# A change to a kernel

A Trainium2 kernel in raw Bass. Each change is traced through the code before it is run; then its result is given, and at the end why.

## The inputs

The reference program's inputs, by name, type and shape:

~~~text
x: float32 [4, 256, 128]
ctx_1024: float32 [4, 1601, 128]
L0_attn_Wq: float32 [128, 128]
L0_attn_Wk: float32 [128, 128]
L0_attn_Wv: float32 [128, 128]
L0_attn_Wb: float32 [4, 128]
L0_attn_conv_q: float32 [128, 4]
L0_attn_conv_k: float32 [128, 4]
L0_attn_conv_v: float32 [128, 4]
L0_attn_fir_s: float32 [4, 32, 3]
L0_attn_fir_m: float32 [4, 32, 15]
L0_attn_fir_l: float32 [4, 32, 63]
L0_attn_gate_w: float32 [4, 5, 128]
L0_attn_gate_b: float32 [4, 5]
L0_attn_log_temp: float32 [4, 1]
L0_attn_eps_param: float32 [4, 1]
L0_attn_norm_w: float32 [32]
L0_attn_Wo: float32 [128, 128]
L0_xattn_w_cq: float32 [128]
L0_xattn_b_cq: float32 []
L0_xattn_w_c: float32 [128]
L0_xattn_b_c: float32 []
L0_xattn_w_q: float32 [128]
L0_xattn_b_q: float32 []
L0_xattn_W_l: float32 [128, 512]
L0_xattn_b_l: float32 [128]
L0_ffn_gamma: float32 [128]
L0_ffn_beta: float32 [128]
L0_ffn_Wg: float32 [8, 128]
L0_ffn_bg: float32 [8]
L0_ffn_W1: float32 [8, 512, 128]
L0_ffn_b1: float32 [8, 512]
L0_ffn_W2: float32 [8, 128, 512]
L0_ffn_b2: float32 [8, 128]
L1_attn_w_qkv: float32 [128, 384]
L1_attn_b_qkv: float32 [384]
L1_attn_w_out: float32 [128, 128]
L1_attn_b_out: float32 [128]
L1_xattn_g_norm: float32 [128]
L1_xattn_null_kv: float32 [2, 64]
L1_xattn_Wq: float32 [128, 1024]
L1_xattn_Wkv: float32 [128, 2048]
L1_xattn_q_scale: float32 [64]
L1_xattn_k_scale: float32 [64]
L1_xattn_Wout: float32 [1024, 128]
L1_xattn_g_out: float32 [128]
L1_ffn_gate_w: float32 [128, 24]
L1_ffn_gate_b: float32 [24]
L1_ffn_w1: float32 [24, 128, 512]
L1_ffn_b1: float32 [24, 512]
L1_ffn_w2: float32 [24, 512, 128]
L1_ffn_b2: float32 [24, 128]
L2_attn_W_disp: float32 [128, 256]
L2_attn_W_val: float32 [128, 128]
L2_attn_rel_pos_emb: float32 [64, 16]
L2_attn_W_strain: float32 [16, 16]
L2_attn_W_pos: float32 [16, 16]
L2_attn_W_bond: float32 [16, 1]
L2_attn_W_dmg: float32 [16, 16]
L2_attn_b_dmg: float32 [16]
L2_attn_W_dmg_out: float32 [16, 1]
L2_attn_b_dmg_out: float32 [1]
L2_attn_W_cproj: float32 [128, 128]
L2_xattn_Wq: float32 [128, 128]
L2_xattn_bq: float32 [128]
L2_xattn_Wk: float32 [128, 128]
L2_xattn_bk: float32 [128]
L2_xattn_Wv: float32 [128, 128]
L2_xattn_bv: float32 [128]
L2_xattn_Wo: float32 [128, 128]
L2_xattn_bo: float32 [128]
L2_ffn_Wqkv: float32 [6, 128, 3072]
L2_ffn_q_scale: float32 [6, 64]
L2_ffn_k_scale: float32 [6, 64]
L2_ffn_Wo: float32 [6, 1024, 128]
L2_ffn_ln_g: float32 [6, 128]
L2_ffn_ln_b: float32 [6, 128]
L2_ffn_W1: float32 [6, 128, 682]
L2_ffn_b1: float32 [6, 682]
L2_ffn_W2: float32 [6, 341, 128]
L2_ffn_b2: float32 [6, 128]
L3_attn_Wr: float32 [128, 128]
L3_attn_Wk: float32 [128, 128]
L3_attn_Wv: float32 [128, 128]
L3_attn_Ww: float32 [128, 128]
L3_attn_Wo: float32 [128, 128]
L3_xattn_Wq1: float32 [16, 128, 8]
L3_xattn_bq1: float32 [16, 8]
L3_xattn_Wk1: float32 [16, 128, 8]
L3_xattn_bk1: float32 [16, 8]
L3_xattn_Wv1: float32 [16, 128, 8]
L3_xattn_bv1: float32 [16, 8]
L3_xattn_Wo1: float32 [128, 128]
L3_xattn_bo1: float32 [128]
L3_xattn_Wq2: float32 [16, 128, 8]
L3_xattn_bq2: float32 [16, 8]
L3_xattn_Wk2: float32 [16, 128, 8]
L3_xattn_bk2: float32 [16, 8]
L3_xattn_Wv2: float32 [16, 128, 8]
L3_xattn_bv2: float32 [16, 8]
L3_xattn_Wo2: float32 [128, 128]
L3_xattn_bo2: float32 [128]
L3_ffn_w_up: float32 [512, 128]
L3_ffn_w_down: float32 [128, 512]
~~~

## The kernel

This version passes the check below. Parts that the changes do not touch are left out, as marked.

~~~python
from contextlib import ExitStack
import numpy as np
import concourse.bass as bass
from concourse import mybir
F32 = mybir.dt.float32
U32 = mybir.dt.uint32
ALU = mybir.AluOpType
ACT = mybir.ActivationFunctionType
AX = mybir.AxisListType
P = 128
B = 4
T = 256
D = 128
NT = B * T // P
TB = T // P
S = 1601
BANK = 512
class Counter:
    def __init__(self, place, name, per=1, ahead=0):
        self.sem = place.semaphore(name)
        self.per, self.ahead = per, ahead
    def nth(self, n, it=0):
        return it * self.per + (n + self.ahead)
# ... lines 24 to 34 left out
    def sbuf(self, name, shape, dt=F32):
        return self.ctx.enter_context(self.nc.sbuf_tensor(f"{self.name}_{name}", shape, dt))
# ... lines 37 to 41 left out
    def counter(self, name, per=1, ahead=0):
        return Counter(self, name, per, ahead)
class Model:
    def __init__(self, nc, ctx, dram):
        place = Place(nc, ctx, "model")
        self.nc, self.dram, self.place = nc, dram, place
# ... lines 48 to 57 left out
    def sbuf(self, name, shape, dt=F32):
        return self.ctx.enter_context(self.m.nc.sbuf_tensor(f"{self.name}_{name}", shape, dt))
    def counter(self, name):
        return self.m.place.counter(f"{self.name}_{name}")
# ... lines 62 to 66 left out
        place = Place(nc, ctx, "load")
# ... lines 68 to 91 left out
def post_norm(m, early, last=False):
# ... lines 93 to 96 left out
        place = Place(nc, ctx, "norm")
# ... lines 98 to 100 left out
        shift = place.sbuf("shift", [P, NT])
# ... lines 102 to 180 left out
        place = Place(nc, ctx, "rows")
# ... lines 182 to 227 left out
CH = T // 32
# ... lines 229 to 251 left out
FIRS = ((0, 3), (1, 15), (5, 63))
FIR_SETS = 21
def delta_project(m, early, kT, kqT, vbT, gates, total):
    nc = m.nc
    H = 4
    Q, K, V, BETA = 0, 1, 2, 3
    with ExitStack() as ctx:
        place = Place(nc, ctx, "proj")
# ... lines 260 to 286 left out
        made = place.counter("made")
# ... lines 288 to 310 left out
        at = {V: ps[0][:, 0:2, :], K: ps[0][:, 2:4, :], Q: ps[1][:, 0:2, :], BETA: ps[1][:, 2:4, :]}
# ... lines 312 to 420 left out
        def _(pool):
# ... lines 422 to 426 left out
            N = FIR_SETS * 4
# ... lines 428 to 525 left out
def delta_inverse(m, kT, kqT, vbT, u, k, wT, attnT):
    nc = m.nc
    H = 4
    LEVELS = 5
    with ExitStack() as ctx:
        place = Place(nc, ctx, "tiles")
# ... lines 532 to 535 left out
        inv = place.sbuf("inv", [P, CH, P])
# ... lines 537 to 539 left out
        vb = place.sbuf("vb", [P, CH, P])
# ... lines 541 to 664 left out
def delta_scan(m, kqT, k, u, wT, attnT, gates, total):
    nc = m.nc
    H = 4
    with ExitStack() as ctx:
        place = Place(nc, ctx, "scan")
# ... lines 670 to 705 left out
        def _(pe):
            for c in range(CH):
                if c:
# ... lines 709 to 715 left out
                    for h in range(H):
                        for b in range(B):
                            on, to = slice(32 * h, 32 * h + 32), slice(32 * b, 32 * b + 32)
                            pe.matmul(ps_s[to, h, 32 + 32 * c:64 + 32 * c], kqT[on, c, 1, b, :], state[on, b, :], start=True, stop=True,
                                      skip_group_check=True)
# ... lines 721 to 762 left out
        def _(dve):
# ... lines 764 to 776 left out
            later = delta[:, 1:, :].rearrange("p c (h d) -> p c h d", d=32)
# ... lines 778 to 797 left out
NORM_RANGE = float(2 ** 20)
KC = -(-S // P)
# ... lines 800 to 805 left out
    for to, source in loads:
# ... lines 807 to 810 left out
def context_attention(m, early, QT, OT, neg_max, scale=1.0, choose=0, w=None, cols=None, out_bias=None, wq=None):
# ... lines 812 to 836 left out
    with ExitStack() as ctx:
        place = Place(nc, ctx, "context")
        keys, w_in, first_in = early.keys, early.w_in, early.first_in
        rows = place.sbuf("rows", [P, 2, KC, D + 1])
        KT = place.sbuf("KT", [P, 2, S]) if choose else keys
        probs = place.sbuf("probs", [P, 2, S])
        rest = place.sbuf("rest", [P, 2, S]) if choose else None
        top = place.sbuf("top", [P, 4, 8])
        PT = place.sbuf("PT", [P, 2, KC, P])
        O = place.sbuf("O", [P, 2, D])
        inv = place.sbuf("inv", [P, NT])
# ... lines 848 to 856 left out
        made = [place.counter(f"made{k}") for k in range(2)]
# ... lines 858 to 860 left out
        probs_ready = place.counter("probs_ready")
# ... lines 862 to 871 left out
        def full(engine, e):
            r = rank[e]
            engine.wait_ge(made[r % 2].sem, made[r % 2].nth(r // 2 + 1))
            return ps_r[:, r % 2, :]
# ... lines 876 to 1040 left out
def bidaf(m, early):
    nc = m.nc
    with ExitStack() as outer:
        keep = Place(nc, outer, "bidaf")
        QT = keep.sbuf("QT", [P, B * T])
# ... lines 1046 to 1048 left out
        context_attention(m, early, QT, c2qT, neg_max, wq=early.wq)
# ... lines 1050 to 1159 left out
    early.before = early.sbuf("before", [P, P])
    early.below = early.sbuf("below", [P, E, E])
    early.own = early.sbuf("own", [P, 1])
# ... lines 1163 to 1181 left out
def moe(m, early, name, E, normed):
    nc = m.nc
    F = 512
    FC = F // P
    HALVES = B * T // BANK
    PAIRS = 2 * B * T
# ... lines 1188 to 1195 left out
    with ExitStack() as ctx:
        place = Place(nc, ctx, "moe")
# ... lines 1198 to 1203 left out
        number, before, below, own, spare, home = early.number, early.before, early.below, early.own, early.spare, early.home
# ... lines 1205 to 1208 left out
        at = place.sbuf("at", [P, NT, 8], U32)
        atf = place.sbuf("atf", [P, NT, 8])
        gate = place.sbuf("gate", [P, NT, 2])
        first = place.sbuf("first", [P, NT, E])
# ... lines 1213 to 1215 left out
        slot = place.sbuf("slot", [P, NT, 2])
# ... lines 1217 to 1491 left out
        def _(pe):
# ... lines 1493 to 1531 left out
            def up(t):
# ... lines 1533 to 1536 left out
                for c in range(FC):
                    mm = pe.matmul(ps_h[:, t % 2, c * P:(c + 1) * P], w[:, t % WEIGHTS, c * P:(c + 1) * P], xT[:, t % 2, :], start=True, stop=True,
                                   skip_group_check=True)
                mm.then_inc(h_made.sem, 1)
            def down(t):
# ... lines 1542 to 1570 left out
def early_narrow(m, early, a):
    H, G, K = 4, 4, a.keys
# ... lines 1573 to 1576 left out
    early.wo = early.sbuf("wo", [P, D])
# ... lines 1578 to 1598 left out
def narrow_attention(m, early, a, qsrc, result=None, following=None):
    nc = m.nc
    H, DH, G = 4, 8, 4
    K = a.keys
    real = K
    W = K + T
    KC = -(-K // P)
# ... lines 1606 to 1608 left out
    J = len(pairs)
    if a.context:
        pieces = [(0, 512), (512, 1024), (1024, 1536)]
        rest = (1536, K)
# ... lines 1613 to 1622 left out
    N = len(score_units)
    assert N == 4 * J
    LEAD = 12
# ... lines 1626 to 1629 left out
    def context_events():
# ... lines 1631 to 1639 left out
        def put(at, key, *e):
            later = [p for p in places if p >= at]
            events.append((later[0] if later and at > places[0] - 8 else at, key) + e)
        for s in range(STEPS):
            put(N * (s + 1) + 2, 6, "lift", s, 0)
            last = N * (s + 1) + LEAD + 4 * (J - 1) + 6
# ... lines 1646 to 1658 left out
    else:
        events = []
        for s in range(STEPS):
# ... lines 1662 to 1669 left out
            last = turned + 7
# ... lines 1671 to 1692 left out
    with ExitStack() as ctx:
        place = Place(nc, ctx, "narrow")
        qk, cols, wv, wo, rows = early.qk, early.cols, early.wv, early.wo, early.rows
# ... lines 1696 to 1709 left out
        inv = place.sbuf("inv", [P, TB, H])
        O = place.sbuf("O", [P, 2, TB, D])
        OT = place.sbuf("OT", [P, T])
# ... lines 1713 to 1729 left out
        probs_ready = place.counter("probs_ready")
# ... lines 1731 to 1765 left out
        def _(sp):
# ... lines 1767 to 1769 left out
            if following is not None:
# ... lines 1771 to 1773 left out
                for h in range(H):
                    for k in range(2):
                        sp.dma_start(following.KQ[32 * h + DH:32 * h + DH + 1, k, :, 0:S], m.dram["c_ones"]).then_inc(following.ones_in.sem, 16)
            if a.context:
                for b in range(B):
# ... lines 1779 to 1782 left out
                    for g in range(G):
                        for h in range(H):
                            at = DH * (H * g + h)
                            sp.dma_start(KQ[32 * h:32 * h + DH, b % 2, g, :], close[at:at + DH, :]).then_inc(KQ_in[b % 2].sem, 16)
# ... lines 1787 to 1803 left out
        def _(pe):
            pe.wait_ge(loaded.sem, loaded.nth(LOADS))
            for e in plan:
# ... lines 1807 to 1811 left out
                if kind == "project":
# ... lines 1813 to 1815 left out
                    if q:
                        mm = pe.matmul(bank[:, c1 - c0:c1 - c0 + T], qk[:, g % (G // SETS), 0:P], qsrc[:, b * T:(b + 1) * T], start=True, stop=True,
                                       skip_group_check=True)
                    mm.then_inc(made.sem, 1)
                elif kind == "value":
                    bank, made = wait_bank_s(pe, e)
                    c0, c1 = value_units[n]
                    for c in range(c0, c1):
                        lo, hi = chunk(c)
                        mm = pe.matmul(bank[0:hi - lo, (c - c0) * D:(c - c0 + 1) * D], xT[:, lo:hi], wv[:, :], start=True, stop=True,
                                       skip_group_check=True)
# ... lines 1827 to 1829 left out
                elif kind == "scores":
# ... lines 1831 to 1839 left out
                    if t is None:
                        at = 0
                        for u in range(TB):
                            lo, hi = rest if a.context else a.reach[u]
                            mm = pe.matmul(bank[:, at:at + hi - lo], Qh[:, u * P:(u + 1) * P], Kh[:, lo:hi], start=True, stop=True,
                                           skip_group_check=True)
# ... lines 1846 to 1869 left out
                elif kind == "times":
                    if n == 0 and g == 0:
                        last = ("value", s, len(value_units) - 1)
                        pe.wait_ge(s_taken.sem, s_taken.nth(s_rank[last] + 1))
# ... lines 1874 to 1876 left out
                    if a.masked:
                        pe.wait_ge(probs_ready.sem, probs_ready.nth(4 * (J * s + n + 1)))
# ... lines 1879 to 1903 left out
                elif kind == "final":
# ... lines 1905 to 1908 left out
                    else:
                        for t in range(TB):
                            mm = pe.matmul(bank[:, t * D:(t + 1) * D], OT[:, t * P:(t + 1) * P], wo[:, :], start=True, stop=True,
                                           skip_group_check=True)
                    mm.then_inc(made.sem, 1)
        @block.scalar
        def _(act):
# ... lines 1916 to 1918 left out
            for e in plan:
# ... lines 1920 to 1932 left out
                elif kind == "turned":
# ... lines 1934 to 1940 left out
                    if a.masked:
                        r = 4 * c + h
                        act.wait_ge(t_taken_dve.sem, t_taken_dve.nth(r + 1))
                        act.activation(probsT[:, c % PROBS, h, 0:wide], maskedT[:, r % 2, :, :].rearrange("p c q -> p (c q)")[:, 0:wide], ACT.Exp)\
                           .then_inc(probs_ready.sem, 1)
# ... lines 1946 to 1948 left out
                elif kind == "take":
# ... lines 1950 to 1952 left out
                    act.activation(OTx[:, :], ps_o[:, 0:T], ACT.Copy).then_inc(pv_taken.sem, 1)
        @block.vector
        def _(dve):
# ... lines 1956 to 1960 left out
            for e in plan:
# ... lines 1962 to 2003 left out
                elif kind == "turned" and a.masked:
# ... lines 2005 to 2007 left out
                    if r >= 2:
                        dve.wait_ge(probs_ready.sem, probs_ready.nth(r - 1))
# ... lines 2010 to 2021 left out
                elif kind == "gather":
                    bank = full_s(dve, e)
                    dve.tensor_copy(OT[:, :], bank[:, 0:T]).then_inc(s_taken.sem, 1)
# ... lines 2025 to 2043 left out
    early.wo = early.sbuf("wo", [P, 8, D])
    early.null = early.sbuf("null", [P, 2, 256])
    early.gains = early.sbuf("gains", [P, 2])
# ... lines 2047 to 2062 left out
        place = Place(nc, ctx, "cosine")
# ... lines 2064 to 2067 left out
def wide_attention(m, early, xnT):
    nc = m.nc
    K = S + 1
    KC = -(-K // P)
# ... lines 2072 to 2075 left out
    N = 4 * NS
# ... lines 2077 to 2132 left out
    with ExitStack() as ctx:
        place = Place(nc, ctx, "wide")
        wq, wk, wv, wo = early.wq, early.wk, early.wv, early.wo
        null, gains, source = early.null, early.gains, early.source
# ... lines 2137 to 2144 left out
        probs = place.sbuf("probs", [P, 2, 2, K])
# ... lines 2146 to 2150 left out
        OT = place.sbuf("OT", [P, 2, 4, P])
        divided = place.sbuf("divided", [P, 4, P])
# ... lines 2153 to 2161 left out
        made = [place.counter(f"made{i}") for i in range(RING)]
        taken_act = place.counter("taken_act")
        taken_dve = place.counter("taken_dve")
# ... lines 2165 to 2173 left out
        def wait_taken(engine, e):
            engine.wait_ge(taken_by(e).sem, taken_by(e).nth(side_rank[e]))
        def wait_made(engine, e):
            i = rank[e] % RING
            engine.wait_ge(made[i].sem, made[i].nth(rank[e] // RING + 1))
        def full(engine, e):
            i = rank[e] % RING
            engine.wait_ge(made[i].sem, made[i].nth(rank[e] // RING + 1))
            return ps[i], taken_by(e)
# ... lines 2183 to 2209 left out
        def _(pe):
            pe.wait_ge(cleared.sem, cleared.nth(2))
            pe.wait_ge(w_in.sem, w_in.nth(16 * 6))
            for e in plan:
                kind, n, i = e
                if kind in ("s1", "s2"):
                    s, pair, tile = n // 4, n % 4 // 2, n % 2
                    if n % 4 == 0 and kind == "s1":
                        wait_taken(pe, ("kt", s, KU - 1))
                        wait_taken(pe, ("qt", s, 0))
# ... lines 2220 to 2252 left out
                elif kind in ("k", "v"):
# ... lines 2254 to 2258 left out
                    for j, c in enumerate(chunks(i)):
# ... lines 2260 to 2263 left out
                        if ends:
                            mm = pe.matmul(out, m.ident[64:66, 0:rows], null[64:66, int(kind == "v"), :], start=False, stop=True,
                                           skip_group_check=True)
# ... lines 2267 to 2292 left out
                elif kind == "wo":
                    wait_taken(pe, ("inv", n, 0))
# ... lines 2295 to 2301 left out
        def _(act):
            act.preload_act_table_set("natural_log_exp_and_others")
            act.wait_ge(cleared.sem, cleared.nth(2))
            for e in plan:
                kind, n, i = e
                if kind in ("k", "q"):
# ... lines 2308 to 2310 left out
                    act.activation(raw[0:rows, u, 0:wide], bank[0:rows, 0:wide], ACT.Copy).then_inc(taken.sem, 1)
# ... lines 2312 to 2318 left out
                elif kind == "kt":
# ... lines 2320 to 2322 left out
                    act.activation(KQ[:, n % 2, :, 2 * i * P:2 * i * P + wide],
                                   bank[:, 0:2 * many * P].rearrange("p (a c) -> p a c", a=2)[:, :, 0:wide], ACT.Copy).then_inc(taken.sem, 1)
# ... lines 2325 to 2344 left out
                elif kind == "turn" and not by_dve(e):
                    to, src, taken = take_turn(act, e)
                    act.activation(to, src, ACT.Copy).then_inc(taken.sem, 1)
                elif kind == "take":
                    bank, taken = full(act, ("pv", n, 0))
                    if n % 4 == 0 and n >= 8:
                        wait_taken(act, ("inv", n // 4 - 2, 0))
                    act.activation(OT[:, n // 4 % 2, n % 4, :], bank[:, 0:P], ACT.Copy).then_inc(taken.sem, 1)
        @block.gpsimd
        def _(pool):
# ... lines 2355 to 2357 left out
            for e in plan:
# ... lines 2359 to 2368 left out
                elif kind == "scale":
# ... lines 2370 to 2373 left out
                    by = rn[0:rows, i, 0:wide // 64].rearrange("p (a o) -> p a o", o=1).broadcast_to([rows, wide // 64, 64])
                    pool.tensor_tensor(v, v, by, ALU.mult).then_inc(scaled.sem, 1)
# ... lines 2376 to 2455 left out
        place = Place(nc, ctx, "rows")
# ... lines 2457 to 2492 left out
        place = Place(nc, ctx, "normed")
# ... lines 2494 to 2549 left out
def peridynamic(m, early):
    nc = m.nc
    J = 64
    H = 16
    E = 16
    G = 2
# ... lines 2556 to 2574 left out
def peridynamic_project(m, early, moved, value, pos, mask, b_out):
    nc = m.nc
    G, J, PAD = 2, 64, 63
    with ExitStack() as ctx:
        place = Place(nc, ctx, "project")
# ... lines 2580 to 2630 left out
def peridynamic_bonds(m, moved, pos, b_dmg, logits, damage):
    nc = m.nc
    G, J, PAD, JB = 2, 64, 63, 16
# ... lines 2634 to 2645 left out
    def first(jb):
# ... lines 2647 to 2651 left out
    with ExitStack() as ctx:
        place = Place(nc, ctx, "bonds")
# ... lines 2654 to 2730 left out
        def _(pe):
            pe.wait_ge(out4_in.sem, out4_in.nth(16))
            for kind, i in plan:
                if kind == "unit":
# ... lines 2735 to 2739 left out
                    for k in range(2):
                        for half in range(2):
                            mm = pe.matmul(ps[32 * c:32 * c + 32, k, half, 0:2 * (T - t0)], out4[:, k, p, :],
                                           act_of[:, i % ACTS, k, 2 * half:2 * half + 2, t0:T], start=(p == 0), stop=(p == 3),
                                           skip_group_check=True)
# ... lines 2745 to 2753 left out
def peridynamic_gather(m, mask, b_out, weights, damage, value):
    nc = m.nc
    J, H, JB = 64, 16, 8
# ... lines 2757 to 2760 left out
    with ExitStack() as ctx:
        place = Place(nc, ctx, "gather")
# ... lines 2763 to 2796 left out
        def first(jb):
# ... lines 2798 to 2896 left out
        def _(act):
# ... lines 2898 to 2905 left out
            for t in range(HALF):
                act.wait_ge(shifted_dve.sem, shifted_dve.nth(t + 1))
                act.activation(weights[:, t, :, :], weights[:, t, :, :], ACT.Exp).then_inc(exp_ready.sem, 1)
                act.activation(damage[:, HALF + t, :, :], damage[:, HALF + t, :, :], ACT.Copy, scale=-10.0).then_inc(scaled.sem, 1)
# ... lines 2910 to 2950 left out
        def _(dve):
            def shift(t):
# ... lines 2953 to 3015 left out
def top_k_cross(m, early):
    with ExitStack() as ctx:
        place = Place(m.nc, ctx, "topk")
        QT = place.sbuf("QT", [P, B * T])
        OT = place.sbuf("OT", [P, B * T])
        neg_max = place.sbuf("neg_max", [P, NT])
        context_attention(m, early, QT, OT, neg_max, scale=D ** -0.5, choose=32, w=early.w, cols=early.cols, out_bias=early.out_bias)
WIN = 32
def early_local(m, early):
    DH, FC = 64, 3
# ... lines 3026 to 3028 left out
    early.wqkv = early.sbuf("wqkv", [P, 2, 3072])
    early.wo = early.sbuf("wo", [P, 2, 8, D])
    early.gains = early.sbuf("gains", [P, 2, 4, DH])
    early.up = early.sbuf("up", [P, 2, 2 * FP + 2 * FC + 3])
    early.down = early.sbuf("down", [P, 2, FC, D])
    early.tables_in = early.counter("tables_in")
    early.qkv_in = [early.counter(f"qkv_in{i}") for i in range(2)]
    early.gains_in = [early.counter(f"gains_in{i}") for i in range(2)]
    early.out_in = [early.counter(f"out_in{i}") for i in range(2)]
    early.gate_in = [early.counter(f"gate_in{i}") for i in range(2)]
# ... lines 3039 to 3044 left out
    early.load(early.gate_in[0], early.down[:, 0, :, :], m.dram["L2_ffn_down"][0, :, :, :])
def local_transformer(m, early):
    with ExitStack() as ctx:
        place = Place(m.nc, ctx, "layers")
# ... lines 3049 to 3051 left out
def local_layers(m, early, Z):
    nc = m.nc
    LAYERS = 6
    H, DH, PAIRS = 16, 64, 8
    SLOTS = 4
    ROUNDS = LAYERS * NT
    GROUPS = LAYERS * B
    FC = 3
    FP = FC * P
    BIAS = 2 * FP
# ... lines 3062 to 3075 stand in the diff
    OF_GROUP = ("xs", "gm", "ga", "gb", "gv", "gx", "gd", "sh")
    def exists(e):
        kind, n = e
        if kind == "table":
            return n < LAYERS
        if kind == "xs":
# ... lines 3082 to 3089 stand in the diff
    def last_round(g):
        return 2 * g + 1
    with ExitStack() as ctx:
        place = Place(nc, ctx, "local")
        xs = place.sbuf("xs", [P, B, WIN + T])
        KT = place.sbuf("KT", [P, 8, 2, WIN + T])
        factors, mask, wqkv, wo, gains, up, down = early.factors, early.mask, early.wqkv, early.wo, early.gains, early.up, early.down
        tables_in, qkv_in, gains_in, out_in, gate_in = early.tables_in, early.qkv_in, early.gains_in, early.out_in, early.gate_in
        eps = place.sbuf("eps", [P, 1])
        table = place.sbuf("table", [P, 2, TB, 4, DH])
        sq = place.sbuf("sq", [P, 2, H, DH])
        turn1 = place.sbuf("turn1", [P, 2, 2, H, DH])
# ... lines 3102 to 3114 stand in the diff
        squares = place.sbuf("squares", [P, T])
        rstd = place.sbuf("rstd", [P, T])
        gate = place.sbuf("gate", [P, FC, T])
        h = place.sbuf("h", [P, FC, T])
        ps = [place.psum(f"ps{i}", [P, 2, BANK]) for i in range(SLOTS)]
# ... lines 3120 to 3122 left out
        made = [place.counter(f"made{i}") for i in range(SLOTS)]
        taken_act = place.counter("taken_act")
        taken_dve = place.counter("taken_dve")
# ... lines 3126 to 3130 left out
        masked_ready = place.counter("masked_ready")
        lowered = place.counter("lowered")
        probs_ready = place.counter("probs_ready")
        shifted_ready = place.counter("shifted_ready")
        squares_ready = place.counter("squares_ready")
# ... lines 3136 to 3141 stand in the diff
            engine.wait_ge(made[r % SLOTS].sem, made[r % SLOTS].nth(r // SLOTS + 1))
        def full(engine, e):
            wait_made(engine, e)
            return ps[rank[e] % SLOTS]
        def wait_taken(engine, e):
            side = taken_dve if e[0] in BY_DVE else taken_act
            engine.wait_ge(side.sem, side.nth(side_rank[e]))
        def empty(pe, e):
            r = rank[e]
            if r >= SLOTS:
                wait_taken(pe, units[r - SLOTS])
# ... lines 3153 to 3179 stand in the diff
            for e in plan:
                kind, n = e
                if e not in rank:
                    continue
                l, b, u = n // NT, n % NT // TB, n % TB
# ... lines 3185 to 3187 left out
                if kind == "q":
                    if n % NT == 0:
                        wait_layer(pe, qkv_in, l)
                    if u == 0:
                        pe.wait_ge(xs_ready.sem, xs_ready.nth(2 if l == 0 else 2 + 2 * ((l - 1) * B + b + 1)))
                elif kind in ("qt", "kt"):
                    pe.wait_ge(rotated.sem, rotated.nth(2 * n + 1 + (kind == "qt")))
# ... lines 3195 to 3210 stand in the diff
                    pe.wait_ge(squares_ready.sem, squares_ready.nth(n + 1))
                elif kind == "ga":
                    if b == 0:
                        wait_layer(pe, gate_in, l, 2)
                    pe.wait_ge(xn_ready.sem, xn_ready.nth(n + 1))
                elif kind == "gd":
                    wait_taken(pe, ("gb", n))
                slot, ready = empty(pe, e)
                if kind in ("q", "k"):
                    at = (kind == "k") * H * DH
# ... lines 3221 to 3248 stand in the diff
                elif kind == "gm":
                    mm = pe.matmul(slot[:, 0, 0:T], m.ones[:, :], shifted[:, :], start=True, stop=True)
                elif kind == "gv":
                    mm = pe.matmul(slot[:, 0, 0:T], m.ones[:, :], squares[:, :], start=True, stop=True)
                elif kind in ("ga", "gb"):
                    for j, f in enumerate((0, 1) if kind == "ga" else (2,)):
                        for side in range(2):
                            mm = pe.matmul(slot[:, side, j * T:(j + 1) * T], up[:, i, side * FP + f * P:side * FP + (f + 1) * P], centred[:, :],
                                           start=True, stop=True, skip_group_check=True)
                elif kind == "gd":
                    for f in range(FC):
                        mm = pe.matmul(slot[:, 0, 0:T], down[:, i, f, :], h[:, f, :], start=(f == 0), stop=(f == FC - 1))
                mm.then_inc(ready.sem, 1)
        @block.scalar
        def _(act):
            act.preload_act_table_set("natural_log_exp_and_others")
            act.activation(xs[0:D // 2, :, WIN:], m.XT[0:D // 2, :].rearrange("p (b t) -> p b t", t=T), ACT.Copy).then_inc(xs_ready.sem, 1)
            act.wait_ge(cleared.sem, cleared.nth(1))
            for e in plan:
# ... lines 3268 to 3272 left out
                if kind in ("q", "k"):
                    slot = full(act, e)
# ... lines 3275 to 3277 left out
                elif kind == "root":
                    if ("ga", (n - 6) // 2) in rank and n % 2 == 0:
                        act.preload_act_table_set("natural_log_exp_and_others")
                    act.wait_ge(ss_ready.sem, ss_ready.nth(n + 1))
# ... lines 3282 to 3292 stand in the diff
                    slot = full(act, e)
                    if u == 0 and n >= 2 * TB:
                        wait_made(act, ("s", n - TB - 1))
# ... lines 3296 to 3309 stand in the diff
                    wait_taken(act, ("wo", last_round(n)))
                    act.activation(shifted[0:D // 2, :], Z[0:D // 2, tokens(n)], ACT.Copy).then_inc(shifted_ready.sem, 1)
                elif kind == "gv":
                    slot = full(act, e)
                    act.activation(rstd[:, :], slot[:, 0, 0:T], ACT.Ln, bias=eps[:, 0:1], scale=1.0 / D).then_inc(taken_act.sem, 1)
                    act.drain()
                    act.activation(rstd[:, :], rstd[:, :], ACT.Exp, scale=-0.5).then_inc(rstd_ready.sem, 1)
                elif kind in ("ga", "gb"):
                    if kind == "ga" and b == 0:
                        wait_layer(act, gate_in, l, 2)
                    slot = full(act, e)
                    for j, f in enumerate((0, 1) if kind == "ga" else (2,)):
                        a = act.activation(gate[:, f, :], slot[:, 1, j * T:(j + 1) * T], ACT.Gelu, bias=up[:, i, BIAS + FC + f:BIAS + FC + f + 1])
                    a.then_inc(gelu_ready.sem, 1)
                elif kind == "xs":
                    wait_taken(act, ("gd", n))
                    act.activation(xs[0:D // 2, b, WIN:], Z[0:D // 2, tokens(n)], ACT.Copy).then_inc(xs_ready.sem, 1)
        @block.gpsimd
        def _(pool):
# ... lines 3329 to 3334 stand in the diff
                if kind in ("q", "k"):
                    j = int(kind == "k")
                    wait_taken(pool, e)
                    pool.tensor_tensor(turn1[:, n % 2, j, :, :], turn1[:, n % 2, j, :, :], turn2[:, j, :, :], ALU.add)
                    if j:
                        pool.drain().then_inc(added.sem, 1)
                elif kind in ("root", "rest"):
                    j = int(kind == "root")
                    if j:
                        pool.wait_ge(root_ready.sem, root_ready.nth(n + 1))
                    v = turn1[:, n % 2, j, :, :]
                    by = ss[:, n % 2, j, :].rearrange("p (h o) -> p h o", o=1).broadcast_to([P, H, DH])
                    pool.tensor_tensor(v, v, by, ALU.mult).then_inc(rotated.sem, 1)
                elif kind == "s":
                    pool.wait_ge(masked_ready.sem, masked_ready.nth(n + 1))
                    v = masked[:, n % 2, :, :, :].rearrange("p h a d -> p (h a) d")
                    over = top[:, n % 2, :, :].rearrange("p h (a o) -> p (h a) o", o=1).broadcast_to([P, H, DH])
# ... lines 3352 to 3356 left out
        def _(dve):
            def make_table(l):
                wait_layer(dve, gains_in, l)
# ... lines 3360 to 3365 left out
            dve.tensor_copy(xs[D // 2:, :, WIN + 1:], m.XT[D // 2:, :].rearrange("p (b t) -> p b t", t=T)[:, :, 0:T - 1]).then_inc(xs_ready.sem, 1)
# ... lines 3367 to 3370 left out
            for e in plan:
# ... lines 3372 to 3378 left out
                elif kind in ("q", "k"):
# ... lines 3380 to 3389 left out
                    dve.tensor_tensor(turn2[:, j, :, 32:], v[:, :, 0:32], factor(1, 32, 64), ALU.mult).then_inc(taken_dve.sem, 1)
# ... lines 3391 to 3395 left out
                elif kind == "s":
                    slot = full(dve, e)
                    both = masked[:, n % 2, :, :, :].rearrange("p h a d -> p (h a) d")
                    dve.tensor_tensor(both, of_heads(slot[:, :, :]),
                                      mask[:, u, :].rearrange("p (o d) -> p o d", o=1).broadcast_to([P, H, DH]), ALU.add)\
                       .then_inc(taken_dve.sem, 1)
                    dve.drain()
                    dve.tensor_reduce(top[:, n % 2, :, :].rearrange("p h a -> p (h a)"), both, AX.X, ALU.max).then_inc(masked_ready.sem, 1)
                elif kind == "exp":
                    dve.wait_ge(probs_ready.sem, probs_ready.nth(n + 1))
                    dve.tensor_reduce(inv[:, n % 2, :, :].rearrange("p a h -> p (a h)"),
                                      probs[:, n % 2, :, :, :].rearrange("p a h d -> p (a h) d"), AX.X, ALU.add)
# ... lines 3408 to 3421 stand in the diff
                    dve.tensor_tensor(to, to, slot[:, 0, 0:P], ALU.add).then_inc(taken_dve.sem, 1)
                elif kind == "sh":
                    dve.drain()
                    dve.tensor_copy(shifted[D // 2:, 1:], Z[D // 2:, n % B * T:(n % B + 1) * T - 1]).then_inc(shifted_ready.sem, 1)
                elif kind == "gm":
                    slot = full(dve, e)
                    dve.scalar_tensor_tensor(out=centred[:, :], in0=slot[:, 0, 0:T], scalar=-1.0 / D, in1=shifted[:, :], op0=ALU.mult, op1=ALU.add)\
                       .then_inc(taken_dve.sem, 1)
                elif kind == "gx":
                    if b == 0:
                        wait_layer(dve, gate_in, l, 2)
                    dve.wait_ge(rstd_ready.sem, rstd_ready.nth(n + 1))
                    dve.scalar_tensor_tensor(out=centred[:, :], in0=centred[:, :], scalar=up[:, i, NORM:NORM + 1], in1=rstd[:, :], op0=ALU.mult, op1=ALU.mult)
                    dve.drain()
                    dve.tensor_scalar(centred[:, :], centred[:, :], up[:, i, NORM + 1:NORM + 2], None, ALU.add).then_inc(xn_ready.sem, 1)
                elif kind in ("ga", "gb"):
                    dve.wait_ge(gelu_ready.sem, gelu_ready.nth(2 * n + 1 + (kind == "gb")))
# ... lines 3439 to 3442 left out
                    a.then_inc(taken_dve.sem, 1)
                elif kind == "gd":
# ... lines 3445 to 3447 left out
                    dve.scalar_tensor_tensor(out=to, in0=slot[:, 0, 0:T], scalar=up[:, i, NORM + 2:NORM + 3], in1=to, op0=ALU.add, op1=ALU.add)\
                       .then_inc(taken_dve.sem, 1)
                elif kind == "xs":
                    dve.drain()
                    dve.tensor_copy(xs[D // 2:, b, WIN + 1:], Z[D // 2:, n % B * T:(n % B + 1) * T - 1]).then_inc(xs_ready.sem, 1)
# ... lines 3453 to 3464 left out
        place = Place(nc, ctx, "recur")
# ... lines 3466 to 3552 left out
def early_ternary(m, early):
    FC = 4
# ... lines 3555 to 3558 left out
def ternary_ffn(m, early):
    nc = m.nc
    F = 512
    FC = F // P
    with ExitStack() as ctx:
        place = Place(nc, ctx, "ternary")
# ... lines 3565 to 3695 left out
def narrow_layout(wq, wk, wv, wo, bq, bk, bv, bo, close=False):
# ... lines 3697 to 3711 left out
def attention_inputs(x):
    made = {}
# ... lines 3714 to 3731 left out
    put("L1_xattn", q=x["L1_xattn_Wq"].reshape(D, 4, 256), k=kv[:, 0:1024].reshape(D, 4, 256), v=kv[:, 1024:].reshape(D, 4, 256), null=null,
        out=x["L1_xattn_Wout"].reshape(8, P, D).transpose(1, 0, 2),
        gains=np.stack([np.tile(x["L1_xattn_q_scale"], 2), np.tile(x["L1_xattn_k_scale"], 2)], axis=1))
# ... lines 3735 to 3737 left out
    made["L0_xattn_b"] = np.concatenate([x[f"L0_xattn_b_{k}"].reshape(1, 1) for k in ("cq", "c", "q")], axis=1)
    made["L0_xattn_W_l"] = x["L0_xattn_W_l"].T.reshape(4, D, D).transpose(1, 0, 2)
    i, j = np.arange(P)[:, None] % 32, np.arange(64)[None, :]
    shut = np.where(j < 32, i > j, j - 32 > i)
    at_start = shut | ((np.arange(P)[:, None] < 32) & (j < 32))
    made["L2_ffn_mask"] = np.stack([np.where(a, np.float32(MASKED), np.float32(0)) for a in (at_start, shut)], axis=1)
    w = x["L2_ffn_Wqkv"]
    by_parity = w[:, :, 2048:].reshape(6, D, 8, 2, 64).transpose(0, 1, 3, 2, 4).reshape(6, D, 1024)
# ... lines 3746 to 3752 stand in the diff
    def pad(a, axis):
        width = [(0, 0)] * a.ndim
        width[axis] = (0, FP - F)
        return np.pad(a, width)
# ... lines 3757 to 3759 left out
    made["L2_ffn_up"] = np.concatenate(sides + columns, axis=2)
    made["L2_ffn_down"] = pad(x["L2_ffn_W2"], 1).reshape(6, 3, P, D).transpose(0, 2, 1, 3)
    made["L0_attn_proj"] = np.stack([x["L0_attn_Wq"].T, x["L0_attn_Wk"].T, x["L0_attn_Wv"].T,
                                     np.repeat(x["L0_attn_Wb"], 32, axis=0).T], axis=1)
    made["L0_attn_conv"] = np.concatenate([x[f"L0_attn_conv_{k}"].T for k in "qkv"]).reshape(1, -1)
    coef = np.concatenate([pad_heads(x[f"L0_attn_fir_{k}"].reshape(D, -1), 1, 4 * n) for k, n in (("s", 1), ("m", 4), ("l", 16))], axis=1)
    made["L0_attn_coef"] = coef.reshape(4, 32, FIR_SETS, 4).transpose(3, 1, 2, 0).reshape(P, -1)
    made["L0_attn_gate"] = x["L0_attn_gate_w"].reshape(20, D).T
# ... lines 3768 to 3792 left out
def expert_inputs(x):
    made = {}
    for name, w1, w2 in [("L0_ffn", "W1", "W2"), ("L1_ffn", "w1", "w2")]:
        up = x[f"{name}_{w1}"]
        down = x[f"{name}_{w2}"]
        down = down.reshape(down.shape[0], -1, P, D).transpose(0, 2, 1, 3).reshape(down.shape[0], P, -1)
# ... lines 3799 to 3803 left out
def constants():
    i = np.arange(P)
    half = np.arange(0, 64, 2, dtype=np.float32)
# ... lines 3807 to 3812 left out
    up = NORM_RANGE ** 0.5
# ... lines 3814 to 3816 left out
    first = (r % 2 == 0) & (c == r + 1)
# ... lines 3818 to 3849 left out
        post_norm(m, None, last=True)
# ... lines 3851 to 3863 left out
    arrays, dram = {}, {}
# ... lines 3865 to 3867 left out
        dram[name] = nc.dram_tensor(f"in_{name}", a.shape, mybir.dt.from_np(a.dtype), kind="ExternalInput").ap()
# ... lines 3869 to 3872 left out
~~~

## The check

Each version is built for the chip and then run in the instruction-level simulator with its race detector on. The run must end, and the outputs must be finite and agree with the reference within bounds. A version can fail by a data race, a semaphore race, a deadlock, NaN or inf, wrong values, a read of memory that it has not written, or a refusal by the build. The simulator fills memory that was never written with NaN and refuses most reads of bytes that still belong to an earlier tile.

## Change 1, to the kernel above

~~~diff
--- before.py
+++ after.py
@@ -3062,14 +3062,14 @@
     NORM = BIAS + 2 * FC
     def rounds():
         for r in range(ROUNDS + 7):
-            yield from [("q", r), ("kt", r - 1), ("exp", r - 2), ("va", r)]
+            yield from [("exp", r - 2), ("q", r), ("kt", r - 1)]
             if r % 2:
                 shift, last = (r - 5) // 2, (r - 7) // 2
-                yield from [("gm", shift), ("k", r), ("pt", r - 2), ("gd", last), ("qt", r - 1), ("sum", r), ("ot", r - 3), ("xs", last),
-                            ("root", r), ("vb", r), ("gv", shift), ("s", r - 1), ("rest", r), ("wo", r - 3), ("o", r - 2), ("gx", shift)]
+                yield from [("gm", shift), ("k", r), ("pt", r - 2), ("gd", last), ("qt", r - 1), ("sum", r), ("xs", last),
+                            ("root", r), ("v", r), ("gv", shift), ("s", r - 1), ("rest", r), ("wo", r - 3), ("o", r - 2), ("gx", shift)]
             else:
                 g = (r - 6) // 2
-                yield from [("k", r), ("pt", r - 2), ("ga", g), ("gb", g), ("qt", r - 1), ("sum", r), ("ot", r - 3), ("root", r), ("vb", r),
+                yield from [("k", r), ("pt", r - 2), ("ga", g), ("gb", g), ("qt", r - 1), ("sum", r), ("root", r), ("v", r),
                             ("s", r - 1), ("rest", r), ("wo", r - 3), ("o", r - 2), ("sh", (r - 4) // 2)]
             if r % NT == 4:
                 yield ("table", r // NT + 1)
@@ -3082,8 +3082,8 @@
             return 0 <= n < GROUPS - B
         return 0 <= n < (GROUPS if kind in OF_GROUP else ROUNDS)
     plan = [e for e in rounds() if exists(e)]
-    BY_DVE = ("q", "k", "o", "s", "wo", "gm", "ga", "gb", "gd")
-    BY_ACT = ("pt", "qt", "kt", "va", "vb", "ot", "gv")
+    BY_DVE = ("q", "k", "s", "wo", "gm", "ga", "gb", "gd")
+    BY_ACT = ("pt", "qt", "kt", "v", "o", "gv")
     units = [e for e in plan if e[0] in BY_DVE + BY_ACT]
     rank = {e: i for i, e in enumerate(units)}
     side_rank = {e: sum((f[0] in BY_DVE) == (e[0] in BY_DVE) for f in units[:i + 1]) for i, e in enumerate(units)}
@@ -3102,13 +3102,12 @@
         turn2 = place.sbuf("turn2", [P, 2, H, DH])
         ss = place.sbuf("ss", [P, 2, 2, H])
         QT = place.sbuf("QT", [P, PAIRS, P])
-        V2 = place.sbuf("V2", [P, 3, 4, BANK])
+        V2 = place.sbuf("V2", [P, 3, 2, 2, BANK])
         masked = place.sbuf("masked", [P, 2, 2, PAIRS, DH])
         top = place.sbuf("top", [P, 2, 2, PAIRS])
         probs = place.sbuf("probs", [P, 2, PAIRS, 2, DH])
         inv = place.sbuf("inv", [P, 2, PAIRS, 2])
         PT = place.sbuf("PT", [P, PAIRS, P])
-        O = place.sbuf("O", [P, PAIRS, 2, DH])
         OT = place.sbuf("OT", [P, PAIRS, P])
         shifted = place.sbuf("shifted", [P, T])
         centred = place.sbuf("centred", [P, T])
@@ -3136,6 +3135,8 @@
         rstd_ready = place.counter("rstd_ready")
         xn_ready = place.counter("xn_ready")
         gelu_ready = place.counter("gelu_ready")
+        V_copied = [place.counter(f"V_copied{k}") for k in range(3)]
+        divided = place.counter("divided")
         block = ctx.enter_context(nc.Block())
         def wait_made(engine, e):
             r = rank[e]
@@ -3153,27 +3154,49 @@
             return ps[r % SLOTS], made[r % SLOTS]
         def wait_layer(engine, arrived, l, many=1):
             engine.wait_ge(arrived[l % 2].sem, arrived[l % 2].nth(16 * many * (l // 2 + 1)))
+        def copies(n):
+            return sum(16 * (6 if r % TB else 4) for r in range(n % 3, n + 1, 3))
         def of_heads(v):
             return v.rearrange("p i c -> p (i c)").rearrange("p (h d) -> p h d", d=DH)
         def tokens(g):
             return slice(g % B * T, (g % B + 1) * T)
         @block.sync
         def _(sp):
-            for l in range(1, LAYERS):
-                i = l % 2
+            def project_weights(l):
                 if l >= 2:
-                    wait_made(sp, ("vb", (l - 1) * NT - 1))
-                sp.dma_start(wqkv[:, i, :], m.dram["L2_ffn_qkv"][l, :, :]).then_inc(qkv_in[i].sem, 16)
+                    wait_made(sp, ("v", (l - 1) * NT - 1))
+                    wait_made(sp, ("k", (l - 1) * NT - 1))
+                sp.dma_start(wqkv[:, l % 2, :], m.dram["L2_ffn_qkv"][l, :, :]).then_inc(qkv_in[l % 2].sem, 16)
                 if l >= 2:
                     sp.wait_ge(table_ready.sem, table_ready.nth(l - 1))
-                sp.dma_start(gains[:, i, :, :], m.dram["L2_ffn_gains"][l:l + 1, :, :].broadcast_to([P, 4, DH])).then_inc(gains_in[i].sem, 16)
+                sp.dma_start(gains[:, l % 2, :, :], m.dram["L2_ffn_gains"][l:l + 1, :, :].broadcast_to([P, 4, DH])).then_inc(gains_in[l % 2].sem, 16)
+            def out_weights(l):
                 if l >= 2:
                     wait_made(sp, ("wo", (l - 1) * NT - 1))
-                sp.dma_start(wo[:, i, :, :], m.dram["L2_ffn_out"][l, :, :, :]).then_inc(out_in[i].sem, 16)
+                sp.dma_start(wo[:, l % 2, :, :], m.dram["L2_ffn_out"][l, :, :, :]).then_inc(out_in[l % 2].sem, 16)
+            def gate_weights(l):
                 if l >= 2:
                     wait_taken(sp, ("gd", (l - 1) * B - 1))
-                sp.dma_start(up[:, i, :], m.dram["L2_ffn_up"][l, :, :]).then_inc(gate_in[i].sem, 16)
-                sp.dma_start(down[:, i, :, :], m.dram["L2_ffn_down"][l, :, :, :]).then_inc(gate_in[i].sem, 16)
+                sp.dma_start(up[:, l % 2, :], m.dram["L2_ffn_up"][l, :, :]).then_inc(gate_in[l % 2].sem, 16)
+                sp.dma_start(down[:, l % 2, :, :], m.dram["L2_ffn_down"][l, :, :, :]).then_inc(gate_in[l % 2].sem, 16)
+            project_weights(1)
+            out_weights(1)
+            gate_weights(1)
+            for n in range(ROUNDS):
+                l, u, k = n // NT, n % TB, n % 3
+                wait_taken(sp, ("v", n))
+                for hp in range(2):
+                    first, later = slice(64 * hp, 64 * hp + 32), slice(64 * hp + 32, 64 * hp + 64)
+                    sp.dma_start(V2[later, k, :, 0, :], V2[first, k, :, 1, :]).then_inc(V_copied[k].sem, 16)
+                    sp.dma_start(V2[first, k, 1, 0, :], V2[later, k, 0, 1, :]).then_inc(V_copied[k].sem, 16)
+                    if u:
+                        sp.dma_start(V2[first, k, 0, 0, :], V2[later, (n - 1) % 3, 1, 1, :]).then_inc(V_copied[k].sem, 16)
+                if l >= 1 and l + 1 < LAYERS and n % NT == 3:
+                    out_weights(l + 1)
+                if l >= 1 and l + 1 < LAYERS and n % NT == 6:
+                    gate_weights(l + 1)
+                if n % NT == NT - 1 and 2 <= l + 2 < LAYERS:
+                    project_weights(l + 2)
         @block.tensor
         def _(pe):
             pe.wait_ge(cleared.sem, cleared.nth(1))
@@ -3195,16 +3218,15 @@
                 elif kind == "s":
                     wait_taken(pe, ("qt", n))
                 elif kind == "pt":
-                    pe.wait_ge(probs_ready.sem, probs_ready.nth(n + 1))
+                    pe.wait_ge(divided.sem, divided.nth(n + 1))
                 elif kind == "o":
-                    wait_taken(pe, ("vb", n))
+                    pe.wait_ge(V_copied[n % 3].sem, V_copied[n % 3].nth(copies(n)))
+                    wait_taken(pe, ("v", n))
                     wait_taken(pe, ("pt", n))
-                elif kind == "ot":
-                    wait_taken(pe, ("o", n))
                 elif kind == "wo":
                     if n % NT == 0:
                         wait_layer(pe, out_in, l)
-                    wait_taken(pe, ("ot", n))
+                    wait_taken(pe, ("o", n))
                 elif kind == "gm":
                     pe.wait_ge(shifted_ready.sem, shifted_ready.nth(2 * n + 2))
                 elif kind == "gv":
@@ -3221,28 +3243,36 @@
                     for j in range(2):
                         mm = pe.matmul(slot[:, j, :], xs[:, b, WIN + u * P:WIN + (u + 1) * P], wqkv[:, i, at + j * BANK:at + (j + 1) * BANK],
                                        start=True, stop=True)
-                elif kind in ("va", "vb"):
+                elif kind == "v":
                     for j in range(2):
-                        w = 4 * u + 2 * (kind == "vb") + j
+                        own = WIN + u * P + 64 * j
                         for hp in range(2):
                             at = 2 * H * DH + hp * BANK
-                            mm = pe.matmul(slot[64 * hp:64 * hp + 64, j, :], xs[:, b, WIN * w:WIN * w + 64], wqkv[:, i, at:at + BANK],
+                            mm = pe.matmul(slot[64 * hp:64 * hp + 64, j, :], xs[:, b, own:own + 64], wqkv[:, i, at:at + BANK],
                                            start=True, stop=True, skip_group_check=True)
-                elif kind in ("qt", "kt", "pt", "ot"):
-                    v = {"qt": turn1[:, n % 2, 0], "kt": turn1[:, n % 2, 1], "pt": probs[:, n % 2], "ot": O[:, :, :, :]}[kind]
+                elif kind in ("qt", "kt", "pt"):
+                    v = {"qt": turn1[:, n % 2, 0], "kt": turn1[:, n % 2, 1], "pt": probs[:, n % 2]}[kind]
                     v = v.rearrange("p h d -> p (h d)") if kind in ("qt", "kt") else v.rearrange("p a h d -> p (a h d)")
                     for p in range(PAIRS):
                         mm = pe.transpose(slot[:, p // 4, (p % 4) * P:(p % 4 + 1) * P], v[:, p * P:(p + 1) * P], m.ident[:, :])
-                elif kind in ("s", "o"):
+                elif kind == "s":
                     for p in range(PAIRS):
                         for j in range(4):
                             w = 4 * u + j
                             for hp in range(2):
                                 half = slice(64 * hp, 64 * hp + 64)
-                                left = QT if kind == "s" else PT
-                                right = KT[half, p, b % 2, WIN * w:WIN * w + 64] if kind == "s" else V2[half, n % 3, j, 64 * p:64 * p + 64]
-                                mm = pe.matmul(slot[32 * j:32 * j + 32, hp, 64 * p:64 * p + 64], left[half, p, 32 * j:32 * j + 32],
-                                               right, start=True, stop=True, skip_group_check=True)
+                                mm = pe.matmul(slot[32 * j:32 * j + 32, hp, 64 * p:64 * p + 64], QT[half, p, 32 * j:32 * j + 32],
+                                               KT[half, p, b % 2, WIN * w:WIN * w + 64], start=True, stop=True, skip_group_check=True)
+                elif kind == "o":
+                    for p in range(0, PAIRS, 2):
+                        for j in range(4):
+                            for odd in range(2):
+                                to = slice(64 * odd, 64 * odd + 64)
+                                for hp in range(2):
+                                    half = slice(64 * hp, 64 * hp + 64)
+                                    at = P * (p // 2) + 32 * j
+                                    mm = pe.matmul(slot[to, hp, at:at + 32], V2[half, n % 3, j // 2, j % 2, 64 * (p + odd):64 * (p + odd) + 64],
+                                                   PT[half, p + odd, 32 * j:32 * j + 32], start=True, stop=True, skip_group_check=True)
                 elif kind == "wo":
                     for p in range(PAIRS):
                         mm = pe.matmul(slot[:, 0, 0:P], wo[:, i, p, :], OT[:, p, :], start=(p == 0), stop=(p == PAIRS - 1))
@@ -3282,11 +3312,11 @@
                     act.activation(ss[:, n % 2, :, :], ss[:, n % 2, :, :], ACT.Ln, scale=NORM_RANGE)
                     act.drain()
                     act.activation(ss[:, n % 2, :, :], ss[:, n % 2, :, :], ACT.Exp, scale=-0.5).then_inc(root_ready.sem, 1)
-                elif kind in ("qt", "pt", "ot"):
+                elif kind in ("qt", "pt", "o"):
                     slot = full(act, e)
-                    to = {"qt": QT, "pt": PT, "ot": OT}[kind]
+                    to = {"qt": QT, "pt": PT, "o": OT}[kind]
                     if n >= 1:
-                        wait_made(act, ({"qt": "s", "pt": "o", "ot": "wo"}[kind], n - 1))
+                        wait_made(act, ({"qt": "s", "pt": "o", "o": "wo"}[kind], n - 1))
                     act.activation(to[:, :, :].rearrange("p a c -> p (a c)"), slot[:, :, :].rearrange("p i c -> p (i c)"), ACT.Copy)\
                        .then_inc(taken_act.sem, 1)
                 elif kind == "kt":
@@ -3296,14 +3326,16 @@
                     act.activation(KT[:, :, b % 2, WIN + u * P:WIN + (u + 1) * P],
                                    slot[:, :, :].rearrange("p i c -> p (i c)").rearrange("p (a c) -> p a c", c=P), ACT.Copy)\
                        .then_inc(taken_act.sem, 1)
-                elif kind in ("va", "vb"):
+                elif kind == "v":
                     slot = full(act, e)
-                    j = 2 * (kind == "vb")
-                    if n >= 3 and kind == "va":
+                    if n >= 3:
                         wait_made(act, ("o", n - 3))
-                    act.activation(V2[:, n % 3, j:j + 2, :], slot[:, :, :], ACT.Copy).then_inc(taken_act.sem, 1)
+                        act.wait_ge(V_copied[(n - 2) % 3].sem, V_copied[(n - 2) % 3].nth(copies(n - 2)))
+                    act.activation(V2[:, n % 3, :, 1, :], slot[:, :, :], ACT.Copy).then_inc(taken_act.sem, 1)
                 elif kind == "exp":
                     act.wait_ge(lowered.sem, lowered.nth(n + 1))
+                    if n >= 2:
+                        wait_made(act, ("pt", n - 2))
                     act.activation(probs[:, n % 2, :, :, :].rearrange("p a h d -> p h a d"), masked[:, n % 2, :, :, :], ACT.Exp)\
                        .then_inc(probs_ready.sem, 1)
                 elif kind == "sh":
@@ -3329,6 +3361,7 @@
             pool.memset(xs[:, :, 0:WIN], 0.0)
             pool.memset(eps[:, :], 1e-5)
             pool.memset(KT[:, :, :, 0:WIN], 0.0)
+            pool.memset(V2[:, :, 0, 0, :], 0.0)
             pool.drain().then_inc(cleared.sem, 1)
             for e in plan:
                 kind, n = e
@@ -3408,14 +3441,9 @@
                     dve.drain()
                     dve.reciprocal(inv[:, n % 2, :, :], inv[:, n % 2, :, :])
                     dve.drain()
-                elif kind == "o":
-                    slot = full(dve, e)
-                    if n >= 1:
-                        wait_made(dve, ("ot", n - 1))
-                    dve.tensor_tensor(O[:, :, :, :].rearrange("p a h d -> p h a d"),
-                                      slot[:, :, :].rearrange("p h (a d) -> p h a d", d=DH),
-                                      inv[:, n % 2, :, :].rearrange("p a (h o) -> p h a o", o=1).broadcast_to([P, 2, PAIRS, DH]), ALU.mult)\
-                       .then_inc(taken_dve.sem, 1)
+                    v = probs[:, n % 2, :, :, :].rearrange("p a h d -> p (a h) d")
+                    by = inv[:, n % 2, :, :].rearrange("p a (h o) -> p (a h) o", o=1).broadcast_to([P, H, DH])
+                    dve.scalar_tensor_tensor(out=v, in0=v, scalar=1.0, in1=by, op0=ALU.mult, op1=ALU.mult).then_inc(divided.sem, 1)
                 elif kind == "wo":
                     slot = full(dve, e)
                     to = Z[:, n % NT * P:(n % NT + 1) * P]
@@ -3746,7 +3774,8 @@
     def and_first(a):
         return np.concatenate([a, a[0:1]], axis=0)
     made["L2_ffn_qkv"] = and_first(np.concatenate([w[:, :, 0:2048], by_parity], axis=2))
-    made["L2_ffn_out"] = and_first(x["L2_ffn_Wo"].reshape(6, 8, P, D).transpose(0, 2, 1, 3))
+    by_chunk_of_out = x["L2_ffn_Wo"].reshape(6, 4, 2, 2, 64, D).transpose(0, 3, 1, 2, 4, 5).reshape(6, 8, P, D)
+    made["L2_ffn_out"] = and_first(by_chunk_of_out.transpose(0, 2, 1, 3))
     gains = [a for k in "qk" for g in [x[f"L2_ffn_{k}_scale"]] for a in (g, np.roll(g, 32, axis=1))]
     made["L2_ffn_gains"] = and_first(np.stack(gains, axis=1))
     F, FP = 341, 384
~~~

### Trace

1. Hunks in order.
- `rounds()`: `exp` moves to the front of a round, `va`/`vb` merge into `v`, and `ot` disappears.
- Unit lists: `o` moves to `BY_ACT` and `v` replaces `va`/`vb`; ranks and the 4 PSUM slots are renumbered.
- Buffers: `V2` becomes `[P, 3, 2, 2, BANK]`; `O` goes.
- Counters: `V_copied[0..2]` and `divided` are new, with helper `copies`.
- `sync`: weight loads become three functions, interleaved with SBUF-to-SBUF copies inside `V2`.
- PE waits: `pt` waits on `divided`; `o` waits on `V_copied`, `v` and `pt`; `wo` waits on `o`.
- PE bodies: `v` projects its own 128 tokens; `o` comes out already transposed.
- ACT: `o` goes into `OT`; `v` and `exp` get new waits.
- Pool: memset of `V2[:, :, 0, 0, :]`.
- DVE: `probs` is scaled in place; the old `o` branch goes.
- Host: rows of `L2_ffn_out` are permuted.

2. Contents of `V2`. Window j needs tokens 128u+32j-32 to 128u+32j+31. `own = WIN + u * P + 64 * j` gives chunk j' tokens 128u+64j' to +63, exactly odd window 2j'+1, stored at `[j', 1]`. Even window 2j' needs as its later half the first 32 tokens of chunk j': `V2[later, k, :, 0, :]` from `V2[first, k, :, 1, :]`. Window 2 takes its first half from the later half of chunk 0, `V2[later, k, 0, 1, :]`. Window 0 at u=1 takes the later half of chunk 1 of round n-1. All match `V2[half, n % 3, j // 2, j % 2, ...]`. The largest column read in `xs` is 32+128+64+64 = 288 = WIN+T, in bounds.

3. Window 0 at u=0 gets no copy into `[first, k, 0, 0]`. Is it unwritten or stale? Round 0 uses slot 0 and round 2 slot 2, both zeroed by the memset. Round 4 uses slot 1, which round 1 filled, so it holds finite values from another sequence. `at_start = shut | ((np.arange(P)[:, None] < 32) & (j < 32))` masks those keys; after the row maximum is subtracted their exponentials must vanish, or the denominator would already be wrong in the earlier version. Zero times a finite value is zero. Harmless.

4. Value order of `o`. The product is `V2[...]` (64 keys × 64 dims) transposed times `PT[half, p + odd, 32j:32j+32]`. Both operands start at partition 64·hp and K is 64. The output is `slot[64*odd.., hp, P*(p//2)+32j ..]`. With p=2c the head is 2(2c+odd)+hp = 4c+2·odd+hp. Flattened to `OT` the chunk index is 4hp+c and the partition 64·odd+d. The host's `reshape(6, 4, 2, 2, 64, D)` is (c, odd, hp, d), and `transpose(0, 3, 1, 2, 4, 5)` gives (hp, c, odd, d): the same order. Columns reach 128·3+96+32 = 512, so all 128 partitions of both banks are filled.

5. PSUM on PE. Could row tiles meet in one bank? The Trainium skill's PSUM page says different row tiles must not write one bank × quadrant at once. Row tile 0 (hp=0) always writes bank 0 of the slot and row tile 64 bank 1, so they never share one. Every product of `s` and `o` has `start=True, stop=True`; none of them accumulates, so cleared bits cost them nothing. `v` uses full K with column halves, as `va` did.

6. Counts on `V_copied`. Each hp issues two DMAs plus one when u=1: 4 or 6 in all, 64 or 96 counts. `copies(n)` sums `16 * (6 if r % TB else 4)` over n%3, n%3+3, ..., n. Slot 0: copies(0)=64, copies(3)=160, copies(6)=224. Can DMAs of n+3 help satisfy PE's wait for n? They follow `wait_taken(sp, ("v", n))` at n+3, and that ACT copy follows `wait_made(act, ("o", n - 3))`, that is, `o` n made after PE's wait. ACT's wait at v n is for round n-2; the next user of that semaphore is round n+1, later on ACT. Each wait demands the whole total issued so far, so partial DMA completions cannot fool it.

7. `V2` hazards. ACT at v n overwrites `[.., 1, ..]` of slot n%3. Its readers are o n-3 (waited), DMAs of n-3 (PE's o n-3 waited for them), and DMAs of n-2 reading across rounds from slot (n-3)%3. That last is covered by `V_copied[(n - 2) % 3].nth(copies(n - 2))`. For n=5: o 2 is made and round 3's DMAs are complete, including the read of slot 2. DMAs of n write `[.., 0, ..]`; the previous reader o n-3 is behind ACT's wait and the previous writers behind that o. The memset comes before `cleared`, which ACT and PE await. Within one round the DMAs write disjoint regions and read only `[.., 1, ..]`.

8. `probs`. ACT writes `probs[n % 2]`, DVE sums, drains, takes the reciprocal, drains, then multiplies in place and increments `divided`; PE's `pt` awaits `divided.nth(n + 1)`. The drains matter, since the Vector page says same-engine read-after-write is not safe without ordering. Overwrite at n+2: `wait_made(act, ("pt", n - 2))` covers both PE's read and DVE's write. `by` is (a h) of `inv` broadcast to `[P, 16, 64]`, matching `v`. Both inputs start at partition 0.

9. Removed waits. The DVE `ot` wait guarded `O`, now gone. `OT` is guarded by `"o": "wo"` at n-1; `wo` n waits for `o` n taken. The loss of `probs_ready` at `pt` is covered through DVE. The reuse of `masked` by DVE at s n (round n+1) still follows DVE's exp n-2 in round n.

10. Deadlock. Does any wait point forward in the plan? In round r, `wo` r-3 precedes `o` r-2, so ACT's wait for wo n-1 is behind it. exp r-2 needs s r-2 from round r-1. pt n needs o n-1 from round n+1. v n needs o n-3 from round n-1. All point backward.

11. Can `sync` block the V copies for ever? After n=8l+3 it waits for wo 8l-1 (round 8l+2). After n=8l+6 it waits for gd 4l-1, where (r-7)//2 = 4l-1 gives round 8l+5. After n=8l+7 it waits for v and k of the same n, plus an old table. All are met by then.
 - Loads for layer l+2 leave after 8l+7 and are needed at table l+2, round 8l+12, and q at 8l+16. `out_weights` runs for 2..5 at l=1..4, as does `gate_weights`; `project_weights` for 2..5 at l=0..3; layer 1 is loaded up front. Each layer is loaded once.

12. Weight reuse. `wqkv` is overwritten after v and k; q precedes them on PE, which completes matmuls in program order. `wo`, `up` and `down` keep their former guards.

13. Legality. ACT's copy from `[P, 2, 512]` to `V2[:, n % 3, :, 1, :]` matches in shape. The copies stay in SBUF with partition as dim 0. `V2` keeps its 24 KiB per partition and `O` frees 4 KiB. Four more semaphores are taken; the total count is in omitted lines and does not enter the verdict.

14. Weighing. No fault was found. The riskiest new access is the cross-round DMA read of `V2[later, (n - 1) % 3, 1, 1, :]`, closed by ACT's wait on `copies(n - 2)` before it refills that slot. The forecast is a pass, with residual doubt over the omitted lines of `q`/`k` handling under the renumbered slots.

Verdict before the run: it passes the check (chance of passing: 86 in 100).

### Result

The version passed the check. It also gave the right result on a Trainium2 chip.

## Why change 1 passed

A near version failed with a semaphore race:

~~~text
SemaphoreRace: PE (I-26720) waits for semaphore $155 local33_V_own >= 32, which can be met by SP (I-26177) (incremented it to 16), SP (I-26179) (incremented it to 32) and also by SP (I-26182) (incremented it to 48), SP (I-26185) (incremented it to 64): on hardware the wait may pass after either.
~~~

From that version to this one (the hunks that bear on the fault; 2 others are left out):

~~~diff
--- before.py
+++ after.py
@@ -3136,6 +3136,5 @@
         xn_ready = place.counter("xn_ready")
         gelu_ready = place.counter("gelu_ready")
-        V_own = place.counter("V_own", per=16 * 2)
-        V_prev = [place.counter(f"V_prev{k}", per=16 * (2, 4)[k]) for k in range(2)]
+        V_copied = [place.counter(f"V_copied{k}") for k in range(3)]
         divided = place.counter("divided")
         block = ctx.enter_context(nc.Block())
@@ -3156,4 +3155,6 @@
         def wait_layer(engine, arrived, l, many=1):
             engine.wait_ge(arrived[l % 2].sem, arrived[l % 2].nth(16 * many * (l // 2 + 1)))
+        def copies(n):
+            return sum(16 * (6 if r % TB else 4) for r in range(n % 3, n + 1, 3))
         def of_heads(v):
             return v.rearrange("p i c -> p (i c)").rearrange("p (h d) -> p h d", d=DH)
@@ -3186,8 +3188,8 @@
                 for hp in range(2):
                     first, later = slice(64 * hp, 64 * hp + 32), slice(64 * hp + 32, 64 * hp + 64)
-                    sp.dma_start(V2[later, k, :, 0, :], V2[first, k, :, 1, :]).then_inc(V_own.sem, 16)
-                    sp.dma_start(V2[first, k, 1, 0, :], V2[later, k, 0, 1, :]).then_inc(V_prev[u].sem, 16)
+                    sp.dma_start(V2[later, k, :, 0, :], V2[first, k, :, 1, :]).then_inc(V_copied[k].sem, 16)
+                    sp.dma_start(V2[first, k, 1, 0, :], V2[later, k, 0, 1, :]).then_inc(V_copied[k].sem, 16)
                     if u:
-                        sp.dma_start(V2[first, k, 0, 0, :], V2[later, (n - 1) % 3, 1, 1, :]).then_inc(V_prev[u].sem, 16)
+                        sp.dma_start(V2[first, k, 0, 0, :], V2[later, (n - 1) % 3, 1, 1, :]).then_inc(V_copied[k].sem, 16)
                 if l >= 1 and l + 1 < LAYERS and n % NT == 3:
                     out_weights(l + 1)
@@ -3219,6 +3221,5 @@
                     pe.wait_ge(divided.sem, divided.nth(n + 1))
                 elif kind == "o":
-                    pe.wait_ge(V_own.sem, V_own.nth(0, n + 1))
-                    pe.wait_ge(V_prev[u].sem, V_prev[u].nth(0, n // 2 + 1))
+                    pe.wait_ge(V_copied[n % 3].sem, V_copied[n % 3].nth(copies(n)))
                     wait_taken(pe, ("v", n))
                     wait_taken(pe, ("pt", n))
@@ -3330,6 +3331,5 @@
                     if n >= 3:
                         wait_made(act, ("o", n - 3))
-                        if (n - 2) % TB:
-                            act.wait_ge(V_prev[1].sem, V_prev[1].nth(0, (n - 2) // 2 + 1))
+                        act.wait_ge(V_copied[(n - 2) % 3].sem, V_copied[(n - 2) % 3].nth(copies(n - 2)))
                     act.activation(V2[:, n % 3, :, 1, :], slot[:, :, :], ACT.Copy).then_inc(taken_act.sem, 1)
                 elif kind == "exp":
~~~

The easiest place to break was the completion count of the `V2` copies. In the near version every round's first copies raise one `V_own`, and PE's wait for 32, round 0's value, could be met by SP's increments to 16 and 32 or by those to 48 and 64. The last two fit round 1, whose copies need only `wait_taken(sp, ("v", n))` and so can be in flight before PE's wait has passed and before round 0's copies have completed. The Trainium skill's DMA page states the rule: two in-flight DMAs sharing a semaphore can fill each other's count, so one semaphore is needed per in-flight slot.

Here `V_copied[k]` is per slot. Its next user is round n+3, whose copies follow `v` n+3 on ACT, behind `wait_made(act, ("o", n - 3))`, that is `o` n, which follows PE's wait. PE asks for `copies(n)`: 64, 160 and 224 for rounds 0, 3 and 6, everything issued on that semaphore so far.

ACT's wait for round n-2 is safe likewise: the next increments belong to round n+1, after a later ACT copy. That wait also protects the cross-round read of `V2[later, (n - 1) % 3, 1, 1, :]` before the slot is refilled.

The trace in hindsight. Step 6 decided it: it asked whether later DMAs on the same semaphore could meet PE's wait and closed this through `o` n, the exact hazard of the near version. Step 7 closed the slot refill. Recounted: copies 64, 160, 224; `V2` 24 KiB; `O` 4 KiB; loads for layers 2 to 5 all stand. Step 3 inferred, without running numbers, that masked weights vanish; the result agrees with it. The doubts left in steps 13 and 14, the semaphore total and the omitted `q`/`k` lines, are settled by the pass.

To carry over. When a change adds DMAs from successive rounds that raise one semaphore, check that the next round's increments of it are ordered after the current wait or after the increments that this wait counts; here one semaphore per buffer slot, with the refill held behind the reader, gives that order.
